# Residual graph convolution and spectral graph layer with on-chip eigendecomposition

A Trainium2 kernel in raw Bass, and a series of changes to it. Each change is traced through the code, then its result is given.

The kernel takes 64 batch entries as 32 pairs through a graph-convolution stage of 22 units per pair; Tensor fills one of four `ring` banks per unit, Scalar evacuates it, and the semaphores `unit` and `evac` count the two sides. Beside the first 21 pairs, all engines but Sync share the Householder steps that reduce the graph matrix, and Vector and Tensor later work out its eigenvalues and eigenvectors. Pool adds the input to each pair's result, Sync saves that sum to `x1_dram`, and the second stage reads it back into eight `xin` slots, normalises it and applies the eigenvectors. Each engine runs its own program, so only counted semaphores order one against another. The seven semaphores in `FROM_ONE` start at 1 because Pool increments each once with a `primer` memset.

## The inputs

The reference program's inputs, by name, type and shape:

~~~text
x: float32 [64, 256, 256]
adj: float32 [256, 256]
L0_gnn_W1: float32 [256, 512]
L0_gnn_W2: float32 [512, 1024]
L0_gnn_W3: float32 [1024, 256]
L1_gnn_W1: float32 [256, 128]
L1_gnn_b1: float32 [128]
L1_gnn_W2: float32 [128, 256]
L1_gnn_b2: float32 [256]
~~~

## The kernel

This version passes the check below. Parts that the changes do not touch are left out, as marked.

~~~python
from contextlib import ExitStack
import concourse.bass as bass
from concourse import mybir
F32 = mybir.dt.float32
ALU = mybir.AluOpType
ACT = mybir.ActivationFunctionType
AX = mybir.AxisListType
P = 128
N = 256
NB = N // P
LAST = N - 2
C0 = 16
KS = 20
ROUNDS = 2
REFINE = 2
ROUNDS_OF = 16
TWO_WAY = P // ROUNDS_OF
LN_EPS = 1e-5
HOUSE = 20
CONSTS = 15
TREE = 7
JOINS = 2 * TREE + 5
SLOTS2 = 8
LEVELS = 4
NEAR = 1e-12
DEFLATE = 0.45 * 8 * 2.0 ** -24 / 2 ** 0.5
def gnn_spectral_kernel(nc, x, adj, g_w1, g_w2, g_w3, s_w1, s_b1, s_w2, s_b2, out):
    B = x.shape[0]
    F = x.shape[2]
    H1 = g_w1.shape[1]
    H2 = g_w2.shape[1]
    HS = s_w1.shape[1]
# ... lines 33 to 35 left out
    x1_dram = nc.dram_tensor("x1_dram", (B, N, F), F32, kind="Internal").ap()
    x1rows = x1_dram.rearrange("n (b p) f -> n p b f", p=P)
    with ExitStack() as ctx:
        def sb(name, shape):
            return ctx.enter_context(nc.sbuf_tensor(name, shape, F32))
        def pb(name, shape):
            return ctx.enter_context(nc.psum_tensor(name, shape, F32))
        def sem(name):
            return ctx.enter_context(nc.semaphore(name))
# ... lines 45 to 67 left out
        A = sb("A", [P, NB, N])
        tmp = sb("tmp", [P, NB, N])
        QT = sb("QT", [P, NB, N])
        V = sb("V", [P, NB, N])
# ... lines 72 to 105 left out
        Y = before_y[:, :].rearrange("p (n b) -> p n b", b=NB)
# ... lines 107 to 110 left out
        VT = shared[:, TREE * N + TREE * P:12 * N].rearrange("p (a n) -> p a n", a=3)
# ... lines 112 to 119 left out
        Z = sb("Z", [P, NB, N])
# ... lines 121 to 125 left out
        T = sb("T", [P, NB, N])
        R = sb("R", [P, NB, N])
        E = sb("E", [P, NB, N])
# ... lines 129 to 132 left out
        U = sb("U", [P, NB, N])
        UT = sb("UT", [P, NB, N])
# ... lines 135 to 185 left out
        LN_AT = (1, 5)
        FROM_ONE = (v_saved, house_v, sturm_v, vec_v, evac, x1_ready, fin_ready)
        primer = sb("primer", [P, len(FROM_ONE)])
        block = ctx.enter_context(nc.Block())
        def blocks(k0):
            return range(1 if k0 + 1 >= P else 0, NB)
        def columns(k0):
            return max(k0, P) if k0 + 1 >= P else k0
        GROUPS = [(0, 3, 10, 0.64), (3, 7, 11, 0.64), (7, 10, 12, 0.64), (10, 11, 12, 0.64), (11, 12, 13, 0.64),
                  (12, 19, 13, 0.62), (19, 21, 14, 0.62)]
        WITH_STEPS = GROUPS[-1][1]
        FIRST_STEP = [sum((b - a) * n for a, b, n, _ in GROUPS[:g]) for g in range(len(GROUPS))]
        TAIL = range(FIRST_STEP[-1] + (GROUPS[-1][1] - GROUPS[-1][0]) * GROUPS[-1][2], LAST)
        PAIRS = B // 2
        REFINE_AT, REFINE_EVERY, TURN_AT, VECTORS_AT = 14, 4, 56, 60
        FIRST_ROUND = WITH_STEPS + 2
        UNITS = [(s, j, q) for s, parts in
                 (("agg", 1), ("hid", NB), ("agg2", H1B // 2), ("hid2", H2B // 2), ("g3", 1), ("res", 1))
                 for j in range(2) for q in range(parts)]
        NU = len(UNITS)
        AT = {n: i for i, n in enumerate(UNITS)}
        SIZE = {"agg": 4, "hid": 4, "agg2": 4, "hid2": 8, "g3": 16, "res": 4}
        PARTS = {"agg": 1, "hid": 1, "agg2": 1, "hid2": 2, "g3": 4, "res": 1}
        FRAGS = [(i, p, PARTS[st]) for i, (st, _, _) in enumerate(UNITS) for p in range(PARTS[st])]
        WORK = [(i, m, SIZE[st] // (2 if st == "hid" else SIZE[st])) for i, (st, _, _) in enumerate(UNITS)
                for m in range(2 if st == "hid" else SIZE[st])]
        def beside(steps, share):
            filled = [([], []) for _ in range(steps)]
            total, done = sum(size for _, _, size in WORK), 0
            for i, m, size in WORK:
                step, place = divmod(done * steps / total, 1)
                filled[int(step)][int(place >= share)].append((i, m))
                done += size
            return filled
        REFLECTORS_AT = 10
        def completed(slot):
            return [i for i, m in slot if m == (2 if UNITS[i][0] == "hid" else SIZE[UNITS[i][0]]) - 1]
        @block.sync
        def _(sp):
# ... lines 225 to 229 left out
            sp.dma_start(c2[:, :], s_b2.rearrange("(o n) -> o n", o=1).to_broadcast([P, F])).then_inc(load_w, 16)
            def load(dst, sems, pair):
                for j in range(2):
                    sp.dma_start(dst[:, j, :, :], xrows[bass.ds(2 * pair + j, 1), :, :, :]
                                 .rearrange("o p b f -> p (o b) f")).then_inc(sems[j], 16)
            def save_pair(pair):
                sp.wait_ge(x1_ready, 2 * pair + 3)
                for j in range(2):
                    sp.dma_start(x1rows[bass.ds(2 * pair + j, 1), :, :, :].rearrange("o p b f -> p (o b) f"),
                                 xres[:, j, :, :]).then_inc(x1_saved, 16)
                sp.wait_ge(x1_saved, 32 * pair + 32)
            load(xl, load_xl, 0)
            load(xres, load_xr, 0)
            sp.wait_ge(h_ready, 2)
            load(xl, load_xl, 1)
            with sp.Fori(0, PAIRS - 2) as t:
                sp.wait_ge(h_ready, 2 * t + 4)
                load(xl, load_xl, t + 2)
                save_pair(t)
                load(xres, load_xr, t + 1)
            save_pair(PAIRS - 2)
            load(xres, load_xr, PAIRS - 1)
            def load_one(b, slot):
                sp.dma_start(xin[:, slot, :, :], x1rows[bass.ds(b, 1), :, :, :]
                             .rearrange("o p b f -> p (o b) f")).then_inc(load_x1[slot], 16)
            def store_one(b, slot):
                sp.wait_ge(fin_ready, b + 2)
                sp.dma_start(outrows[bass.ds(b, 1), :, :, :].rearrange("o p b f -> p (o b) f"),
                             xin[:, slot, :, :]).then_inc(stored, 16)
                sp.wait_ge(stored, 16 * b + 16)
            for b in range(SLOTS2):
                load_one(b, b)
            save_pair(PAIRS - 1)
            with sp.Fori(0, B // SLOTS2 - 1) as t:
                for s in range(SLOTS2):
                    store_one(SLOTS2 * t + s, s)
                    load_one(SLOTS2 * (t + 1) + s, s)
            for s in range(SLOTS2):
                store_one(B - SLOTS2 + s, s)
        @block.gpsimd
        def _(pool):
            pool.memset(ones[:, :], 1.0).then_inc(consts, 1)
            pool.memset(below[:, :, :], 1.0).then_inc(consts, 1)
            pool.memset(ident[:, :, :], 0.0).then_inc(consts, 1)
            pool.memset(mhalf[:, :], -0.5).then_inc(consts, 1)
            pool.memset(Eb[:, :], 0.0).then_inc(consts, 1)
            pool.memset(V[:, :, :], 0.0).then_inc(consts, 1)
            for i, value in enumerate((-1.0 / F, 1.0 / F, LN_EPS, -1.0)):
                pool.memset(coef[:, i, :], value).then_inc(consts, 1)
            for i, first in enumerate(FROM_ONE):
                pool.memset(primer[:, i:i + 1], 0.0).then_inc(first, 1)
            pool.wait_ge(consts, 10)
            pool.affine_select(out=ident[:, :, :], in_=ident[:, :, :], compare_op=ALU.not_equal, fill=1.0, base=0,
                               pattern=[[P, NB], [-1, N]], channel_multiplier=1).then_inc(consts, 1)
            pool.affine_select(out=below[:, :, :], in_=below[:, :, :], compare_op=ALU.is_gt, fill=0.0, base=0,
                               pattern=[[P, NB], [-1, N]], channel_multiplier=1).then_inc(consts, 1)
            pool.iota(cut[:, :], pattern=[[1, KS]], base=1, channel_multiplier=0,
                      allow_small_or_imprecise_dtypes=True).then_inc(consts, 1)
            pool.iota(cut0[:, :], pattern=[[1, C0]], base=1, channel_multiplier=C0,
                      allow_small_or_imprecise_dtypes=True).then_inc(consts, 1)
            pool.iota(index[:, :], pattern=[[P, NB]], base=0, channel_multiplier=1,
                      allow_small_or_imprecise_dtypes=True).then_inc(consts, 1)
            pool.wait_ge(consts, CONSTS)
            def keep_reflector(k, b0):
                pool.wait_ge(v_ready, k + 1)
                pool.tensor_copy(Eb[:, bass.ds(k, 1)], sc[:, 4:5])
                pool.tensor_copy(V[:, b0:NB, bass.ds(k, 1)].squeeze(2), v[:, b0:NB]).then_inc(v_saved, 1)
            def ln_minus_mean(pair, j):
                st = stat[:, j, :, :]
                n = 2 * pair + j
                pool.wait_ge(ln_sum, n + 1)
                pool.tensor_tensor(st[:, 1, :], st[:, 0, :], coef[:, 0, :], ALU.mult).then_inc(ln_mean, 1)
            def ln_scale(pair, j):
                st = stat[:, j, :, :]
                n = 2 * pair + j
                pool.wait_ge(ln_sq, n + 1)
                pool.tensor_tensor(st[:, 3, :], st[:, 2, :], coef[:, 1, :], ALU.mult).then_inc(ln_p, 1)
                pool.wait_ge(ln_p, 4 * n + 1)
                pool.tensor_tensor(st[:, 3, :], st[:, 3, :], coef[:, 2, :], ALU.add).then_inc(ln_p, 1)
                pool.wait_ge(ln_p, 4 * n + 2)
                pool.tensor_tensor(st[:, 4, :], st[:, 3, :], mhalf[:, :], ALU.pow).then_inc(ln_p, 1)
                pool.wait_ge(ln_p, 4 * n + 3)
                pool.tensor_tensor(st[:, 5, :], st[:, 1, :], st[:, 4, :], ALU.mult).then_inc(ln_p, 1)
            def add_x(pair, j):
                pool.wait_ge(load_xr[j], 16 * pair + 16)
                pool.wait_ge(evac, NU * pair + AT["res", j, 0] + 2)
                pool.tensor_tensor(xres[:, j, :, :], xres[:, j, :, :], res[:, j, :, :], ALU.add).then_inc(x1_ready, 1)
            for j in range(2):
                ln_minus_mean(0, j)
                ln_scale(0, j)
            for (first, last, steps, share), k0 in zip(GROUPS, FIRST_STEP):
                with pool.Fori(first, last) as t:
                    for s in range(steps):
                        keep_reflector(steps * t + (k0 - steps * first) + s, blocks(k0)[0])
                        if s in LN_AT:
                            ln_minus_mean(t + 1, LN_AT.index(s))
# ... lines 326 to 346 left out
            for l in range(TREE):
                pool.tensor_tensor(crossed[:, l, :, :], gramV[:, :, :],
                                   halves[:, l, :].unsqueeze(1).to_broadcast([P, 2, P]), ALU.mult).then_inc(crossed_s, 1)
            with pool.Fori(WITH_STEPS, PAIRS - 1) as t:
                for j in range(2):
                    ln_minus_mean(t + 1, j)
# ... lines 353 to 355 left out
            for j in range(2):
                add_x(PAIRS - 1, j)
            def ln2_scalars(pair, s):
                b = 2 * pair + s
                pool.wait_ge(ln2_v, 4 * NB * pair + 4 * NB)
                pool.tensor_tensor(rs[:, s, 0, :], mv[:, s, :, 1], coef[:, 2, :], ALU.add).then_inc(ln2_p, 1)
                pool.wait_ge(ln2_p, 4 * b + 1)
                pool.tensor_tensor(rs[:, s, 1, :], rs[:, s, 0, :], mhalf[:, :], ALU.pow).then_inc(ln2_p, 1)
                pool.wait_ge(ln2_p, 4 * b + 2)
                pool.tensor_tensor(rs[:, s, 2, :], mv[:, s, :, 0], rs[:, s, 1, :], ALU.mult).then_inc(ln2_p, 1)
                pool.wait_ge(ln2_p, 4 * b + 3)
                pool.tensor_tensor(rs[:, s, 3, :], rs[:, s, 2, :], coef[:, 3, :], ALU.mult).then_inc(ln2_p, 1)
            with pool.Fori(0, PAIRS) as t:
                for s in range(2):
                    ln2_scalars(t, s)
        @block.scalar
        def _(act):
            act.wait_ge(deg_ready, 1)
            act.activation(small[:, 3, :], small[:, 2, :], ACT.Sqrt).then_inc(deg_root, 1)
            def step_root(k, c0):
                act.wait_ge(house_v, HOUSE * k + 2)
                act.activation(squares[:, c0:N], xr[:, c0:N], ACT.Square, accum_out=root_s[:, 0:1]).then_inc(sq, 1)
                act.wait_ge(sq, k + 1)
                act.activation(root_s[:, 1:2], root_s[:, 0:1], ACT.Sqrt, bias=tiny[:, 0:1]).then_inc(root, 1)
            def ln_sums(pair, j):
                act.wait_ge(load_xl[j], 16 * pair + 16)
                for b in range(NB):
                    ins = act.activation(h[:, j, b, :], xl[:, j, b, :], ACT.Copy, accum_out=stat[:, j, 0, b:b + 1])
                ins.then_inc(ln_sum, 1)
            def ln_squares(pair, j):
                act.wait_ge(ln_mean, 2 * pair + j + 1)
                for b in range(NB):
                    ins = act.activation(h[:, j, b, :], xl[:, j, b, :], ACT.Square,
                                         bias=stat[:, j, 1, b:b + 1], accum_out=stat[:, j, 2, b:b + 1])
                ins.then_inc(ln_sq, 1)
            def ln_apply(pair, j):
                act.wait_ge(ln_p, 4 * (2 * pair + j) + 4)
                for b in range(NB):
                    ins = act.activation(h[:, j, b, :], xl[:, j, b, :], ACT.Relu,
                                         bias=stat[:, j, 5, b:b + 1], scale=stat[:, j, 4, b:b + 1])
                ins.then_inc(h_ready, 1)
            LN = (ln_sums, ln_squares, ln_apply)
            def evacuate(pair, i):
                stage, j, q = UNITS[i]
                dst = {"agg": lambda: aggT[:, j, :, :], "hid": lambda: hid[:, j, q:q + 1, :],
                       "agg2": lambda: agg2T[:, j, 2 * q:2 * q + 2, :],
                       "hid2": lambda: hid2T[:, j, 2 * q:2 * q + 2, :],
                       "g3": lambda: g3[:, j, :, :], "res": lambda: res[:, j, :, :]}[stage]()
                act.wait_ge(unit, NU * pair + i + 1)
                if stage == "res":
                    act.wait_ge(x1_ready, 2 * pair + j + 1)
                act.activation(dst.rearrange("p a n -> p (a n)"), ring[i % 4][:, :],
                               ACT.Relu if stage in ("hid", "hid2") else ACT.Copy).then_inc(evac, 1)
            for j in range(2):
                for part in LN:
                    part(0, j)
            for (first, last, steps, share), k0 in zip(GROUPS, FIRST_STEP):
                work_beside = beside(steps, share)
                with act.Fori(first, last) as t:
                    for s in range(steps):
                        k = steps * t + (k0 - steps * first) + s
                        step_root(k, columns(k0))
                        for i in completed(work_beside[s - 1][1]) if s else []:
                            evacuate(t, i)
                        for j, at in enumerate(LN_AT):
                            if 0 <= s - at < 6 and (s - at) % 2 == 0:
                                LN[(s - at) // 2](t + 1, j)
                        for i in completed(work_beside[s][0]):
# ... lines 424 to 432 left out
            def save_join(n):
                act.wait_ge(t_made, n + 1)
                if n < 2 * TREE and n % 2 == 0:
                    ins = act.activation(Gn[:, :, :].rearrange("p a n -> p (a n)"), ps[0][:, 0:2 * P],
                                         ACT.Copy, scale=-1.0)
                elif n < 2 * TREE:
                    ins = act.activation(Tt[:, :, :, :].rearrange("p o a n -> p (o a n)"), ps[1][:, :], ACT.Copy)
                elif n == 2 * TREE:
                    ins = act.activation(Rn[:, :], ps[0][:, 0:N], ACT.Copy, scale=-1.0)
                elif n == 2 * TREE + 1:
                    ins = act.activation(QT[:, :, :].rearrange("p a n -> p (a n)"), ps[1][:, :], ACT.Copy)
                elif n == 2 * TREE + 2:
                    ins = act.activation(M2[:, :], ps[0][:, 0:N], ACT.Copy)
                elif n == 2 * TREE + 3:
                    ins = act.activation(Xn[:, :], ps[0][:, N:2 * N], ACT.Copy, scale=-1.0)
                else:
                    ins = act.activation(QT[:, 1, :], ps[1][:, 0:N], ACT.Copy)
                ins.then_inc(t_saved, 1)
            def pair_body(pair, more, joins=False):
                for f, (i, part, parts) in enumerate(FRAGS):
                    if joins and 0 <= f - REFLECTORS_AT < JOINS:
                        save_join(f - REFLECTORS_AT)
                    if part < parts - 1:
                        continue
                    evacuate(pair, i)
                    for j in range(2):
                        if more and AT["hid2", j, 0] <= i < AT["hid2", j, 0] + len(LN):
                            LN[i - AT["hid2", j, 0]](pair + 1, j)
            with act.Fori(WITH_STEPS, FIRST_ROUND) as t:
                pair_body(t, True)
            pair_body(FIRST_ROUND, True, True)
            with act.Fori(FIRST_ROUND + 1, PAIRS - 2) as t:
                pair_body(t, True)
            act.wait_ge(z_root_in, 1)
            act.activation(nrm[:, 1, :], nrm[:, 0, :], ACT.Sqrt).then_inc(z_root, 1)
            pair_body(PAIRS - 2, True)
            pair_body(PAIRS - 1, False)
            def normalise(pair, slot):
                for j in range(2):
                    act.wait_ge(ln2_p, 4 * (2 * pair + j) + 4)
                    for r in range(NB):
                        ins = act.activation(h2[:, (slot + j) % 4, r, :], xin[:, slot + j, r, :], ACT.Relu,
                                             bias=rs[:, j, 3, r:r + 1], scale=rs[:, j, 1, r:r + 1])
                    ins.then_inc(h2_ready, 1)
            def save_turned(pair):
                for j in range(2):
                    act.wait_ge(turned, 2 * pair + j + 1)
                    act.activation(h2T[:, j, :, :].rearrange("p a n -> p (a n)"), p2[j][0][:, :],
                                   ACT.Copy).then_inc(turned_saved, 1)
            def save_back(pair):
                for j in range(2):
                    act.wait_ge(back, 2 * pair + j + 1)
                    act.activation(backT[:, j, :], p2[j][2][:, 0:N], ACT.Copy).then_inc(back_saved, 1)
            def second(pair, q, more):
                if more > 0:
                    save_turned(pair + 1)
                save_back(pair)
                if more > 1:
                    normalise(pair + 2, 2 * ((q + 2) % (SLOTS2 // 2)))
            normalise(0, 0)
            normalise(1, 2)
            save_turned(0)
            with act.Fori(0, B // SLOTS2 - 1) as t:
                for q in range(SLOTS2 // 2):
                    second(SLOTS2 // 2 * t + q, q, 2)
            for q in range(SLOTS2 // 2):
                second(PAIRS - SLOTS2 // 2 + q, q, SLOTS2 // 2 - 1 - q)
        @block.vector
        def _(dve):
            count = [0]
            def link(ins):
                count[0] += 1
                ins.then_inc(setup_v, 1)
                dve.wait_ge(setup_v, count[0])
            def flat(t):
                return t[:, :, :].rearrange("p b n -> p (b n)")
# ... lines 509 to 518 left out
            link(dve.tensor_tensor(small[:, 1, :], small[:, 1, :], small[:, 0, :], ALU.subtract))
            dve.tensor_scalar(small[:, 2, :], small[:, 1, :], 1e-30, None, ALU.max).then_inc(deg_ready, 1)
            dve.wait_ge(deg_root, 1)
            link(dve.reciprocal(small[:, 4, :], small[:, 3, :]))
# ... lines 523 to 541 left out
                def done(i):
                    dve.wait_ge(house_v, HOUSE * k + i + 1)
                def at(ins):
                    ins.then_inc(house_v, 1)
# ... lines 546 to 642 left out
                def at(ins):
                    ins.then_inc(sturm_v, 1)
                    sturm[0] += 1
                    return sturm[0]
                def minus_points(g):
                    i, n = ROUNDS_OF * g, ROUNDS_OF if g < TWO_WAY else 1
                    for d, diag in ((0, Db[:, i:i + n]), (1, Db[:, N - n - i:N - i][:, ::-1])):
                        ins = dve.tensor_tensor(piv[g % 2][:, 0:n, d, :],
                                                diag.unsqueeze(2).to_broadcast([P, n, W]),
                                                pts.unsqueeze(1).to_broadcast([P, n, W]), ALU.subtract)
                        made = at(ins)
                    return made
# ... lines 655 to 695 left out
            for a in range(2):
                link(dve.scalar_tensor_tensor(dgs[:, :], gramV[:, a, :], 1.0, ident[:, 0, 0:P], ALU.mult, ALU.mult,
                                              accum_out=dg[:, a:a + 1]))
            link(dve.tensor_scalar(dg[:, 0:2], dg[:, 0:2], 0.5, 1e-36, ALU.mult, ALU.max))
            link(dve.reciprocal(dg[:, 2:4], dg[:, 0:2]))
            for o in range(2):
# ... lines 702 to 723 left out
            dve.scalar_tensor_tensor(lam[:, :], step[:, 0:1].to_broadcast([P, NB]), 0.5, lo[:, :],
                                     ALU.mult, ALU.add).then_inc(lam_ready, 1)
            dve.wait_ge(lam_ready, 1)
            dve.wait_ge(t_saved, JOINS)
            lam_all = lam[:, :].unsqueeze(1).to_broadcast([P, N, NB])
            link(dve.tensor_tensor(Y[:, :, :], Db[:, :].unsqueeze(2).to_broadcast([P, N, NB]), lam_all, ALU.subtract))
            link(dve.tensor_copy(Qfb[:, :, 0:NB], Y[:, :, :]))
            link(dve.tensor_copy(Qfb[:, :, NB:2 * NB], Y[:, ::-1, :]))
            chains = [slice(0, NB), slice(NB, 2 * NB)]
            for i in range(N - 1):
                for d, lane in enumerate(chains):
                    if i:
                        dve.wait_ge(vec_v, 4 * i + d)
                    dve.reciprocal(Rfb[:, i, lane], Qfb[:, i, lane]).then_inc(vec_v, 1)
                for d, (lane, off) in enumerate(zip(chains, (i, N - 2 - i))):
                    dve.wait_ge(vec_v, 4 * i + 2 + d)
                    dve.scalar_tensor_tensor(Qfb[:, i + 1, lane], Rfb[:, i, lane], ne2[:, off:off + 1],
                                             Qfb[:, i + 1, lane], ALU.mult, ALU.add).then_inc(vec_v, 1)
            dve.wait_ge(vec_v, 4 * (N - 1) + 1)
            RF, QF = Rfb[:, 0:N - 1, :], Qfb[:, 1:N, :]
            link(dve.tensor_scalar(RF, RF, 1e20, None, ALU.min))
            for lane, offs, diag in ((chains[0], ne2[:, 0:N - 1], Y[:, :, :]),
                                     (chains[1], ne2[:, 0:N - 1][:, ::-1], Y[:, ::-1, :])):
                link(dve.tensor_tensor(QF[:, :, lane], RF[:, :, lane],
                                       offs.unsqueeze(2).to_broadcast([P, N - 1, NB]), ALU.mult))
# ... lines 749 to 853 left out
            for b in range(NB):
                link(dve.tensor_scalar(shift[:, b, :], c2[:, :], usum[:, b:b + 1], None, ALU.mult))
            def statistics(j, slot, turn):
                dve.wait_ge(load_x1[slot], 16 * turn + 16)
                for r in range(NB):
                    dve.bn_stats(bn[:, j, r, :], xin[:, slot, r, :]).then_inc(ln2_v, 1)
            def aggregate(j):
                for r in range(NB):
                    dve.bn_aggr(mv[:, j, r, :], bn[:, j, r, :]).then_inc(ln2_v, 1)
            def save_proj(pair, j):
                dve.wait_ge(projected, 2 * pair + j + 1)
                dve.tensor_copy(proj[:, j, :, :].rearrange("p a d -> p (a d)"),
                                p2[j][1][:, 0:NB * HS]).then_inc(proj_saved, 1)
            def save_spec(pair, j):
                dve.wait_ge(spectral, 2 * pair + j + 1)
                dve.tensor_tensor(spec[:, j, :, :],
                                  p2[j][1][:, NB * HS:2 * NB * HS].rearrange("p (a d) -> p a d", a=NB),
                                  floor.unsqueeze(1).to_broadcast([P, NB, HS]), ALU.max).then_inc(spec_saved, 1)
            def add_shift(j, slot):
                dve.tensor_tensor(xin[:, slot, :, :], xin[:, slot, :, :], shift[:, :, :], ALU.add).then_inc(shifted, 1)
            def add_x1(pair, j, slot):
                dve.wait_ge(s_out, 2 * pair + j + 1)
                dve.wait_ge(shifted, 2 * pair + j + 1)
                dve.tensor_tensor(xin[:, slot, :, :], p2[j][3][:, :].rearrange("p (a n) -> p a n", a=NB),
                                  xin[:, slot, :, :], ALU.add).then_inc(fin_ready, 1)
            def body(pair, q, more, turn):
                for j in range(2):
                    save_proj(pair, j)
                for j in range(2):
                    save_spec(pair, j)
                if more:
# ... lines 885 to 888 left out
                    dve.wait_ge(ln2_v, 4 * NB * (pair + 2) + 2 * NB)
                    dve.wait_ge(h2_ready, 2 * pair + 4)
                else:
                    dve.wait_ge(h2_ready, 2 * pair + 2)
                add_shift(0, 2 * q)
                if more:
# ... lines 895 to 899 left out
            for pair in range(2):
                if pair > 0:
                    dve.wait_ge(ln2_v, 4 * NB * pair)
                    dve.wait_ge(h2_ready, 2 * pair)
                for j in range(2):
                    statistics(j, 2 * pair + j, 0)
# ... lines 906 to 908 left out
            with dve.Fori(0, B // SLOTS2 - 1) as t:
                for q in range(SLOTS2 // 2):
                    body(SLOTS2 // 2 * t + q, q, True, t)
            for q in range(SLOTS2 // 2):
                body(PAIRS - SLOTS2 // 2 + q, q, q < SLOTS2 // 2 - 2, B // SLOTS2 - 1)
        @block.tensor
        def _(pe):
# ... lines 916 to 922 left out
            def row(dst, col, bl):
                for b in bl:
                    ins = pe.transpose(dst[:, P * b:P * b + P], col(b).to_broadcast([P, P]), ident[:, 0, 0:P])
                return ins
            pe.wait_ge(dis_ready, 1)
            row(p_q, lambda b: small[:, 7, b:b + 1], range(NB)).then_inc(dis_rows, 1)
            def group(dst, terms):
                return [(dst, a, b, n == 0, n == len(terms) - 1) for n, (a, b) in enumerate(terms)]
            def unit_matmuls(i):
# ... lines 932 to 939 left out
                if stage == "agg2":
                    return sum([group(half[c], [(hid[:, j, b, P * (2 * q + c):P * (2 * q + c) + P], weightT[:, b, :])
                                                for b in range(NB)]) for c in range(2)], [])
                if stage == "hid2":
                    return sum([group(half[c], [(w2[:, d, P * (2 * q + c):P * (2 * q + c) + P], agg2T[:, j, d, :])
                                                for d in range(H1B)]) for c in range(2)], [])
                if stage == "g3":
                    return sum([group(half[m], [(hid2T[:, j, d, P * m:P * m + P], w3[:, d, :]) for d in range(H2B)])
                                for m in range(NB)], [])
                return sum([group(half[m], [(weightT[:, b, P * m:P * m + P], g3[:, j, b, :]) for b in range(NB)])
                            for m in range(NB)], [])
            BEFORE = {"hid": "agg", "agg2": "hid", "hid2": "agg2", "g3": "hid2", "res": "g3"}
            def unit_waits(pair, i):
                stage, j, _ = UNITS[i]
                if stage == "agg":
                    pe.wait_ge(h_ready, 2 * pair + j + 1)
                    pe.wait_ge(evac, NU * pair + 1)
                else:
                    need = max(n for n, (st, jj, _) in enumerate(UNITS) if st == BEFORE[stage] and jj == j)
                    pe.wait_ge(evac, NU * pair + max(need, i - 4) + 2)
            def work(pair, i, first, last):
                if first == 0:
                    unit_waits(pair, i)
                mms = unit_matmuls(i)
                for dst, a, b, start, stop in mms[first:last]:
                    ins = pe.matmul(dst, a, b, start=start, stop=stop)
                if last == len(mms):
                    ins.then_inc(unit, 1)
            def fragment(pair, f):
                i, part, parts = FRAGS[f]
                n = len(unit_matmuls(i)) // parts
                work(pair, i, n * part, n * part + n)
            def step_x(k, bl):
                pe.wait_ge(col_ready, k + 1)
                row(p_x, lambda b: xc[:, b:b + 1], bl).then_inc(xrow, 1)
            def step_q(k, bl):
                pe.wait_ge(q_ready, k + 1)
                row(p_q, lambda b: qcol[:, b:b + 1], bl).then_inc(qrow, 1)
            pe.wait_ge(load_w, 16 * 7)
            pe.wait_ge(w_ready, 1)
            for (first, last, steps, share), k0 in zip(GROUPS, FIRST_STEP):
                bl = blocks(k0)
                work_beside = beside(steps, share)
                with pe.Fori(first, last) as t:
                    for s in range(steps):
                        k = steps * t + (k0 - steps * first) + s
                        step_x(k, bl)
                        for i, m in work_beside[s][0]:
# ... lines 988 to 997 left out
            pe.matmul(p_x[:, 5:6], A[:, NB - 1, N - 2:N - 1].to_broadcast([P, P]), ident[:, NB - 1, N - 1:N],
                      start=True, stop=True).then_inc(diag_rows, 1)
            pe.wait_ge(v_saved, LAST + 1)
            for a in range(2):
# ... lines 1002 to 1016 left out
            def cross(l):
                if l == 0:
                    pe.wait_ge(t0_ready, 1)
                    pe.wait_ge(crossed_s, TREE)
                    pe.wait_ge(found_ready, 1)
                else:
                    pe.wait_ge(t_saved, 2 * l)
                for a in range(2):
                    ins = pe.matmul(ps[0][:, P * a:P * a + P], crossed[:, l, a, :], Tt[:, 0, a, :],
                                    start=True, stop=True)
                ins.then_inc(t_made, 1)
            def join(l):
                pe.wait_ge(t_saved, 2 * l + 1)
                for a in range(2):
                    upper, lower = ps[1][:, P * a:P * a + P], ps[1][:, N + P * a:N + P * a + P]
                    pe.matmul(upper, eye, Tt[:, 0, a, :], start=True, stop=False)
                    pe.matmul(upper, Tt[:, 1, a, :], Gn[:, a, :], start=False, stop=True)
                    pe.matmul(lower, eye, Tt[:, 1, a, :], start=True, stop=False)
                    ins = pe.matmul(lower, Gn[:, a, :], Tt[:, 1, a, :], start=False, stop=True)
                ins.then_inc(t_made, 1)
            def first_rows(_):
                pe.wait_ge(t_saved, 2 * TREE)
                pe.matmul(ps[0][:, 0:N], Tt[:, 0, 0, :], VT[:, 0:2, :].rearrange("p a n -> p (a n)"), start=True, stop=True).then_inc(t_made, 1)
            def first_applied(_):
                pe.wait_ge(t_saved, 2 * TREE + 1)
                for b in range(NB):
                    pe.matmul(ps[1][:, N * b:N * b + N], eye, ident[:, b, :], start=True, stop=False)
                    ins = pe.matmul(ps[1][:, N * b:N * b + N], VT[:, b, :], Rn[:, :], start=False, stop=True)
                ins.then_inc(t_made, 1)
            def second_rows(_):
                pe.wait_ge(t_saved, 2 * TREE + 2)
                pe.matmul(ps[0][:, 0:N], V[:, 1, P:2 * P], QT[:, 1, :], start=True, stop=True).then_inc(t_made, 1)
            def second_solved(_):
                pe.wait_ge(t_saved, 2 * TREE + 3)
                pe.matmul(ps[0][:, N:2 * N], Tt[:, 0, 1, :], M2[:, :], start=True, stop=True).then_inc(t_made, 1)
            def second_applied(_):
                pe.wait_ge(t_saved, 2 * TREE + 4)
                pe.matmul(ps[1][:, 0:N], eye, QT[:, 1, :], start=True, stop=False)
                pe.matmul(ps[1][:, 0:N], VT[:, 2, :], Xn[:, :], start=False, stop=True).then_inc(t_made, 1)
            joins = [(part, l) for l in range(TREE) for part in (cross, join)]
            joins += [(part, 0) for part in (first_rows, first_applied, second_rows, second_solved, second_applied)]
            for f in range(len(FRAGS)):
# ... lines 1059 to 1061 left out
                fragment(FIRST_ROUND, f)
            with pe.Fori(FIRST_ROUND + 1, PAIRS - 2) as t:
                for f in range(len(FRAGS)):
                    fragment(t, f)
            def product(bank, lhs, rhs):
                for m in range(NB):
                    for b in range(NB):
                        ins = pe.matmul(bank[:, N * m:N * m + N], lhs[:, b, P * m:P * m + P], rhs[:, b, :],
                                        start=b == 0, stop=b == NB - 1)
                return ins
            def eigenvalue_row():
                pe.wait_ge(lam_ready, 1)
                row(ps[3], lambda b: lam[:, b:b + 1], range(NB)).then_inc(lam_top, 1)
            def turn_z(n):
                pe.wait_ge(z_ready, n + 1)
                for b in range(NB):
                    for c in range(NB):
                        ins = pe.transpose(ps[0][:, N * c + P * b:N * c + P * b + P], Z[:, b, P * c:P * c + P],
                                           ident[:, 0, 0:P])
                ins.then_inc(z_turned, 1)
            def gram_and_tz(n):
                pe.wait_ge(zt_ready, n + 1)
                product(ps[1], Zt, Zt)
                product(ps[2], T, Zt).then_inc(gram, 1)
            def ztz(n):
                pe.wait_ge(tz_ready, n + 1)
                product(ps[0], Zt, up).then_inc(gram, 1)
            def correction(n):
                pe.wait_ge(e_ready, n + 1)
                product(ps[1], Z, E)
                product(ps[2], E, Z).then_inc(ze_ready, 1)
            def eigenvectors(_):
                pe.wait_ge(zt_ready, REFINE + 2)
                product(ps[1], QT, Zt)
                product(ps[2], Zt, QT).then_inc(u_made, 1)
                pe.matmul(ps[3][:, N:2 * N], c1[:, 0:1].to_broadcast([P, P]), v2[:, :], start=True, stop=True)
                pe.transpose(ps[3][:, 0:P], c1[:, 0:1].to_broadcast([P, P]), ident[:, 0, 0:P]).then_inc(bias_rows, 1)
            pe.wait_ge(t_saved, JOINS)
            eigenvalue_row()
            between = [(turn_z, 0)] + [(part, n) for n in range(REFINE) for part in (gram_and_tz, ztz, correction)]
            BETWEEN = dict(zip(range(REFINE_AT, 2 * len(FRAGS), REFINE_EVERY), between))
            BETWEEN[TURN_AT] = (turn_z, 1)
            BETWEEN[VECTORS_AT] = (eigenvectors, 0)
            for n in range(2 * len(FRAGS)):
                if n in BETWEEN:
                    part, arg = BETWEEN[n]
                    part(arg)
                fragment(PAIRS - 2 + n // len(FRAGS), n % len(FRAGS))
            def run(mms):
                for dst, a, b, start, stop in mms:
                    ins = pe.matmul(dst, a, b, start=start, stop=stop)
                return ins
            def turn_features(pair, s):
                for j in range(2):
                    pe.wait_ge(h2_ready, 2 * pair + j + 1)
                    for f in range(FB):
                        for r in range(NB):
                            ins = pe.transpose(p2[j][0][:, N * f + P * r:N * f + P * r + P],
                                               h2[:, 2 * s + j, r, P * f:P * f + P], ident[:, 0, 0:P])
                    ins.then_inc(turned, 1)
            def second(pair, s, more):
                for j in range(2):
                    pe.wait_ge(turned_saved, 2 * pair + j + 1)
                    run(sum([group(p2[j][1][:, HS * r:HS * r + HS],
                                   [(h2T[:, j, f, P * r:P * r + P], v1[:, f, :]) for f in range(FB)])
                             for r in range(NB)], [])).then_inc(projected, 1)
                for j in range(2):
                    pe.wait_ge(proj_saved, 2 * pair + j + 1)
                    run(sum([group(p2[j][1][:, HS * (NB + m):HS * (NB + m) + HS],
                                   [(U[:, r, P * m:P * m + P], proj[:, j, r, :]) for r in range(NB)])
                             for m in range(NB)], [])).then_inc(spectral, 1)
                if more:
                    turn_features(pair + 1, (s + 1) % 2)
                for j in range(2):
                    pe.wait_ge(spec_saved, 2 * pair + j + 1)
                    run(group(p2[j][2][:, 0:N],
                              [(spec[:, j, m, :], UT[:, m, :]) for m in range(NB)])).then_inc(back, 1)
                for j in range(2):
                    pe.wait_ge(back_saved, 2 * pair + j + 1)
                    pe.wait_ge(fin_ready, 2 * pair + 1)
                    run(sum([group(p2[j][3][:, F * m:F * m + F], [(backT[:, j, P * m:P * m + P], v2[:, :])])
                             for m in range(NB)], [])).then_inc(s_out, 1)
            turn_features(0, 0)
            pe.wait_ge(u_saved, 2)
            with pe.Fori(0, PAIRS // 2 - 1) as t:
                for s in range(2):
                    second(2 * t + s, s, True)
            for s in range(2):
                second(PAIRS - 2 + s, s, s == 0)
_INS = ["x", "adj", "L0_gnn_W1", "L0_gnn_W2", "L0_gnn_W3", "L1_gnn_W1", "L1_gnn_b1", "L1_gnn_W2", "L1_gnn_b2"]
_OUTS = [((64, 256, 256), "float32")]
def kernel(**inputs):
    import numpy as _np
    import concourse.bacc as _bacc
    from concourse import mybir as _mybir
    from concourse.bass_utils import run_bass_kernel_spmd as _run
    nc = _bacc.Bacc("TRN2", target_bir_lowering=False, num_devices=1)
    arrays, args = {}, []
    for name in _INS:
        a = _np.ascontiguousarray(inputs[name])
        arrays[f"in_{name}_dram"] = a
        args.append(nc.dram_tensor(f"in_{name}_dram", a.shape, _mybir.dt.from_np(a.dtype), kind="ExternalInput").ap())
    for i, (shape, dtype) in enumerate(_OUTS):
        dt = _mybir.dt.from_np(_np.dtype(dtype))
        args.append(nc.dram_tensor(f"out_{i}_dram", shape, dt, kind="ExternalOutput").ap())
# ... lines 1167 to 1170 left out
~~~

## The check

Each version is built for the chip and then run in the instruction-level simulator with its race detector on. The run must end, and the outputs must be finite and agree with the reference within bounds. A version can fail by a data race (a PSUM bank conflict among them), a semaphore race, a deadlock, NaN or inf, wrong values, a read of memory that it has not written, or a refusal by the build. The simulator fills memory that was never written with NaN and refuses most reads of bytes that still belong to an earlier tile.

## Change 1, to the kernel above

~~~diff
--- before.py
+++ after.py
@@ -733,7 +733,7 @@
             for i in range(N - 1):
                 for d, lane in enumerate(chains):
                     if i:
-                        dve.wait_ge(vec_v, 4 * i + d)
+                        dve.wait_ge(vec_v, 4 * i - 1 + d)
                     dve.reciprocal(Rfb[:, i, lane], Qfb[:, i, lane]).then_inc(vec_v, 1)
                 for d, (lane, off) in enumerate(zip(chains, (i, N - 2 - i))):
                     dve.wait_ge(vec_v, 4 * i + 2 + d)
~~~

The wait on `vec_v` ahead of each `reciprocal` into `Rfb` after the first step is lowered by one. Two things are to be checked: whether `vec_v` at `4 * i - 1 + d` implies that the same lane's `scalar_tensor_tensor` has finished writing `Qfb[:, i, lane]`, and whether the wait at `4 * i + 2 + d` still implies that `Rfb[:, i, lane]` is complete.

`vec_v` stands in `FROM_ONE`, so it starts at 1. Each step adds four counts in program order: two reciprocals, then two `scalar_tensor_tensor` updates. In step 0 the reciprocals bring it to 2 and 3, and the updates, which write `Qfb[:, 1, lane]`, bring it to 4 and 5. In step 1 the lane 0 reciprocal now waits for `4 * 1 - 1 + 0`, which is 3. The two reciprocals alone reach 3, so this read of `Qfb[:, 1, 0:2]` has no wait on its writer, which is count 4. Lane 1 waits for 4 and misses count 5 in the same way.

At `4 * i + 2 + d` the value is the primer, `4 * i` earlier counts and `d + 1` reciprocals of step `i`. `Rfb[:, i, lane]` is complete there.

The Trainium skill's page "VectorE: DVE Perf Modes" reports stale same-engine reads between consecutive ops, removed by one intervening op. One intervenes here, so that measured harm does not apply on a chip; the race detector still looks for the semaphore, and the read of `Qfb` is a data race.

Verdict: it fails with a data race.

Result: the version failed with a data race.

~~~text
RaceCondition: Single-core race (core 0)
READ(shared) without proper synchronization with prior op WRITE(shared) which is DVE instruction #7965, but this READ is only synchronized with DVE instructions through #7964.
Prior Instruction I-13912 : DVE TensorScalarPtr wait:S[vec_v]>=2 out=[dt.float32@shared_set+4:[[3072, 128], [1, 2]]] in=[dt.float32@shared_set+1024:[[3072, 128], [1, 2]], dt.float32@ne2_set:[[256, 128], [1, 1]], dt.float32@shared_set+4:[[3072, 128], [1, 2]]] op0=AluOpType.mult reverse0=False op1=AluOpType.add reverse1=False apply_transpose=False is_tensor_scalar_addr=False is_scalar_tensor_tensor=True is_tensor_tensor_scan=False negate_second_output=False  update:S[vec_v]++1
[cut]
~~~

## Change 2, to the kernel above

~~~diff
--- before.py
+++ after.py
@@ -247,8 +247,6 @@
                 load(xl, load_xl, t + 2)
                 save_pair(t)
                 load(xres, load_xr, t + 1)
-            save_pair(PAIRS - 2)
-            load(xres, load_xr, PAIRS - 1)
             def load_one(b, slot):
                 sp.dma_start(xin[:, slot, :, :], x1rows[bass.ds(b, 1), :, :, :]
                              .rearrange("o p b f -> p (o b) f")).then_inc(load_x1[slot], 16)
@@ -259,6 +257,8 @@
                 sp.wait_ge(stored, 16 * b + 16)
             for b in range(SLOTS2):
                 load_one(b, b)
+            save_pair(PAIRS - 2)
+            load(xres, load_xr, PAIRS - 1)
             save_pair(PAIRS - 1)
             with sp.Fori(0, B // SLOTS2 - 1) as t:
                 for s in range(SLOTS2):
@@ -277,7 +277,7 @@
             for i, value in enumerate((-1.0 / F, 1.0 / F, LN_EPS, -1.0)):
                 pool.memset(coef[:, i, :], value).then_inc(consts, 1)
             for i, first in enumerate(FROM_ONE):
-                pool.memset(primer[:, i:i + 1], 0.0).then_inc(first, 1)
+                pool.memset(primer[:, i:i + 1], 0.0).then_inc(first, 2 if first is evac else 1)
             pool.wait_ge(consts, 10)
             pool.affine_select(out=ident[:, :, :], in_=ident[:, :, :], compare_op=ALU.not_equal, fill=1.0, base=0,
                                pattern=[[P, NB], [-1, N]], channel_multiplier=1).then_inc(consts, 1)
~~~

The first `load_one` calls move ahead of `save_pair(PAIRS - 2)` and the last `xres` load, and `evac` is primed with 2. Two things are to be checked: whether every wait on `evac` still implies that the evacuation it names has finished, and whether the `x1rows` read and the `xin` slots written by the moved loads are ready by then.

`evac` counts the primer plus one per finished evacuation. `unit_waits` asks for `NU * pair + max(need, i - 4) + 2`, so with a primer of 1 the value for unit n is first reached when unit n has been evacuated. With a primer of 2 each value is reached one evacuation early. In pair 0 the first `hid` unit is `i` = 2 with `need` = 0, so it waits for 2, which the primer alone supplies.

`BEFORE` makes `agg` the source of `hid`: those matmuls read `aggT[:, 0]`. Scalar writes `aggT[:, 0, :, :]` in `evacuate(0, 0)` after waiting for `unit` at 1, the increment of the last `agg` matmul of unit 0, which precedes the `hid` matmuls on Tensor. Nothing orders this write against the `hid` read, so `aggT` is raced over, and a chip could multiply whatever `aggT` held before.

The moved loads read rows 0 to 7, pairs 0 to 3, after the loop has waited for `x1_saved` through pair 29. `statistics` reads a slot only after `load_x1[slot]`. These loads come far after pair 0, where the race already stands.

Verdict: it fails with a data race.

Result: the version failed with a data race.

~~~text
RaceCondition: Single-core race (core 0)
WRITE(aggT) without proper synchronization with prior op READ(aggT) which is PE instruction #17, but this WRITE is only synchronized with PE instructions through #12.
Prior Instruction I-16605 :  PE Matmult wait:S[evac]>=R[PE_tmp_16602] out=[dt.float32@ps6_set:[[512, 128], [1, 512]]] in=[dt.float32@w1_set:[[1024, 128], [1, 512]], dt.float32@aggT_set:[[1024, 128], [1, 128]]] start_tensor_calc=True stop_tensor_calc=False tile_size=(128, 128) tile_position=(0, 0) 
Current Instruction I-1848 : ACT Activation wait:S[unit]>=R[Activation_tmp_1845] out=[dt.float32@aggT_set:[[1024, 128], [1, 512]]] in=[dt.float32@ps4_set:[[512, 128], [1, 512]], 0, 1, 0] func=ActivationFunctionType.Copy  update:S[evac]++1
~~~

## Change 3, to the kernel above

~~~diff
--- before.py
+++ after.py
@@ -1111,8 +1111,10 @@
                 for dst, a, b, start, stop in mms:
                     ins = pe.matmul(dst, a, b, start=start, stop=stop)
                 return ins
-            def turn_features(pair, s):
-                for j in range(2):
+            def turn_features(pair, s, start=False):
+                for j in range(2):
+                    if start and j:
+                        pe.wait_ge(evac, NU * PAIRS + 1)
                     pe.wait_ge(h2_ready, 2 * pair + j + 1)
                     for f in range(FB):
                         for r in range(NB):
@@ -1141,7 +1143,7 @@
                     pe.wait_ge(fin_ready, 2 * pair + 1)
                     run(sum([group(p2[j][3][:, F * m:F * m + F], [(backT[:, j, P * m:P * m + P], v2[:, :])])
                              for m in range(NB)], [])).then_inc(s_out, 1)
-            turn_features(0, 0)
+            turn_features(0, 0, True)
             pe.wait_ge(u_saved, 2)
             with pe.Fori(0, PAIRS // 2 - 1) as t:
                 for s in range(2):
~~~

The first `turn_features` call gains a wait for `evac` at `NU * PAIRS + 1` before its `j = 1` transposes. Two things are to be checked: whether `evac` reaches that value without anything that Tensor issues after the wait, and whether the `j = 0` transposes into `p2[0][0]`, which do not take this wait, are ordered after earlier accesses to that bank by `h2_ready`.

`evac` starts at 1 and each of 22 * 32 = 704 units adds one, so its final count is 705, exactly `NU * PAIRS + 1`. Tensor issues every unit, in its step loops and its `fragment` calls, before `turn_features(0, 0, True)`. Scalar finishes `pair_body(PAIRS - 1, False)` before its first `normalise`. The last evacuation, `res` of `j` = 1, waits for `x1_ready` 64, which is `add_x(31, 0)`; that add needs `evac` 704 and the last `xres` load, which follows `save_pair(30)` at `x1_ready` 63. None of this needs Tensor work behind the new wait, so 705 is reached.

The `j` = 0 transposes wait for `h2_ready` 1. That increment follows `ln2_p` 4 from Pool's `ln2_scalars`, which stands behind `add_x(31, 1)` and its wait for `evac` 682 + 21 + 2 = 705. All evacuations are finished by then. `ln2_scalars` also waits for `ln2_v` 8, from `statistics` and `aggregate`, which Vector issues after the linked `shift` updates that close its eigenvector part. Tensor's own earlier writes come first, since the Trainium skill's page "TensorE: Matmul & The Clock Gate" has matmuls complete in program order.

Verdict: it passes the check.

Result: the version passed the check.

## Change 4, on top of change 3

~~~diff
--- before.py
+++ after.py
@@ -953,10 +953,10 @@
                 stage, j, _ = UNITS[i]
                 if stage == "agg":
                     pe.wait_ge(h_ready, 2 * pair + j + 1)
-                    pe.wait_ge(evac, NU * pair + 1)
+                    pe.wait_ge(evac, NU * pair + j + 1)
                 else:
                     need = max(n for n, (st, jj, _) in enumerate(UNITS) if st == BEFORE[stage] and jj == j)
-                    pe.wait_ge(evac, NU * pair + max(need, i - 4) + 2)
+                    pe.wait_ge(evac, NU * pair + max(need, i - 4) + 3)
             def work(pair, i, first, last):
                 if first == 0:
                     unit_waits(pair, i)
@@ -1114,7 +1114,7 @@
             def turn_features(pair, s, start=False):
                 for j in range(2):
                     if start and j:
-                        pe.wait_ge(evac, NU * PAIRS + 1)
+                        pe.wait_ge(evac, NU * PAIRS + 2)
                     pe.wait_ge(h2_ready, 2 * pair + j + 1)
                     for f in range(FB):
                         for r in range(NB):
~~~

The waits on `evac` in `unit_waits` are raised by `j` for `agg` and by one for other stages, and the one in `turn_features` by one. Two things are to be checked: whether `evac`, as primed, reaches `NU * PAIRS + 2`, and whether each value awaited in `unit_waits` is reached by evacuating only units that Tensor has already issued.

`evac` starts at 1 and gains 22 * 32 = 704, so it ends at 705. `turn_features` waits for `NU * PAIRS + 2`, 706, which never arrives. That wait stands behind all of Tensor's units, and an earlier wait stops Tensor first.

In pair 11 the second `g3` unit is `i` = 19 with `need` = 17, so it waits for 242 + 17 + 3 = 262: unit 18 must be evacuated. The group `(11, 12, 13, 0.64)` has 13 steps and begins at step 122. The work sizes total 144; unit 18 ends with the matmul at 119 and unit 19 starts at 120. 119 * 13 / 144 is 10.74 and 120 * 13 / 144 is 10.83, so both fall in the second list of step 10.

Scalar evacuates that list's units in step 11, after `step_root(133)`, which waits for `house_v` at `HOUSE * 133 + 2`. The row that `step_root(133)` squares starts from `step_x(133, bl)`, behind the parked matmul on Tensor. Tensor needs unit 18's evacuation, Scalar needs step 133, and step 133 needs Tensor: `evac` stays at 1 + 242 + 18 = 261.

Verdict: it deadlocks.

Result: the version deadlocked.

~~~text
DeadlockException: Deadlock detected!
simulate(): machine quiescent with 59 timeline(s) still parked — deadlock:
  core 0 I-1092: parked on SemWait { wait: SyncWait { sync_type: semaphore, id: 129, ant_name: Some("v_ready"), wait_mode: sem_ge_imm, wait_value: Some(134), wait_reg: None }, receive_overhead_ns: 35 }
  core 0 I-1093: parked on DeviceAcquire { device: Engine { engine: Pool, component: WAIT_STAGE }, role: OTHER, parts: DeviceParts { mask: 65535, mode: 0 } }
  core 0 I-1095: parked on DeviceAcquire { device: Engine { engine: Pool, component: WAIT_STAGE }, role: OTHER, parts: DeviceParts { mask: 65535, mode: 0 } }
  core 0 I-1096: parked on DeviceAcquire { device: Engine { engine: Pool, component: WAIT_STAGE }, role: OTHER, parts: DeviceParts { mask: 65535, mode: 0 } }
[cut]
~~~
